# A change to a kernel

A Trainium2 kernel in Tile for eight cores. Each change is traced through the code before it is run; then its result is given, and at the end why.

## The inputs

From the reference program:

~~~python
kernel_name = 'mk_macaron_d1_jaxref_r8_aeec90'
_drawn_inputs = setup_float32
def setup_float32(seed: int=0):
    np.random.seed(seed)
    _w = jnp.asarray
    def _L0_attn_setup():
        import jax, jax.numpy as jnp
        import numpy as np
        B, L, D, P = (4, 512, 128, 32)
        EPS = 1e-08
        def _feature_map(x):
            return jax.nn.elu(x) + 1.0
        key = jax.random.key(0)
        kx, kq, kk, kv, kp = jax.random.split(key, 5)
        x = jax.random.normal(kx, (B, L, D), dtype=jnp.float32)
        scale = 1.0 / np.sqrt(D)
        Wq = jax.random.uniform(kq, (D, D), jnp.float32, -scale, scale)
        Wk = jax.random.uniform(kk, (D, D), jnp.float32, -scale, scale)
        Wv = jax.random.uniform(kv, (D, D), jnp.float32, -scale, scale)
        g = jax.random.normal(kp, (D, P), dtype=jnp.float32)
        proj, _ = jnp.linalg.qr(g, mode='reduced')
        return {'x': x, 'Wq': Wq, 'Wk': Wk, 'Wv': Wv, 'proj': proj}
    _L0_attn_in = _L0_attn_setup()
    def _L0_ffn_setup():
        import jax, jax.numpy as jnp
        import numpy as np
        D_MODEL = 128
        D_FF = 512
        N_EXPERTS = 4
        key = jax.random.key(0)
        ks = jax.random.split(key, 8)
        s_in = 1.0 / np.sqrt(D_MODEL)
        s_ff = 1.0 / np.sqrt(D_FF)
        x = jax.random.normal(ks[0], (4, 256, D_MODEL), dtype=jnp.float32)
        W1 = jax.random.uniform(ks[1], (N_EXPERTS, D_MODEL, D_FF), jnp.float32, -s_in, s_in)
        b1 = jax.random.uniform(ks[2], (N_EXPERTS, D_FF), jnp.float32, -s_in, s_in)
        W2 = jax.random.uniform(ks[3], (N_EXPERTS, D_FF, D_MODEL), jnp.float32, -s_ff, s_ff)
        b2 = jax.random.uniform(ks[4], (N_EXPERTS, D_MODEL), jnp.float32, -s_ff, s_ff)
        Wg = jax.random.uniform(ks[5], (D_MODEL, N_EXPERTS), jnp.float32, -s_in, s_in)
        bg = jax.random.uniform(ks[6], (N_EXPERTS,), jnp.float32, -s_in, s_in)
        return {'x': x, 'W1': W1, 'b1': b1, 'W2': W2, 'b2': b2, 'Wg': Wg, 'bg': bg}
    _L0_ffn_in = _L0_ffn_setup()
    _d = {'L0_attn_x': _L0_attn_in['x'], 'L0_attn_Wq': _L0_attn_in['Wq'], 'L0_attn_Wk': _L0_attn_in['Wk'], 'L0_attn_Wv': _L0_attn_in['Wv'], 'L0_attn_proj': _L0_attn_in['proj'], 'L0_ffn_W1': _L0_ffn_in['W1'], 'L0_ffn_b1': _L0_ffn_in['b1'], 'L0_ffn_W2': _L0_ffn_in['W2'], 'L0_ffn_b2': _L0_ffn_in['b2'], 'L0_ffn_Wg': _L0_ffn_in['Wg'], 'L0_ffn_bg': _L0_ffn_in['bg']}
    _x0 = _d['L0_attn_x']
    _d['L0_attn_x'] = jax.random.normal(jax.random.fold_in(jax.random.key(0), 1), (2, 2048, 128), dtype=_x0.dtype)
    del _x0
    return _d
def setup_float32(seed=0):
    import zlib
    import numpy as np
    out = dict(_drawn_inputs(seed))
    spreads = {}
    factors = {}
    for name, (base, spread) in spreads.items():
        noise = np.random.default_rng([zlib.crc32(name.encode()), seed]).standard_normal(out[name].shape)
        drawn = base * np.exp(spread * noise) if base else spread * noise
        out[name] = jnp.asarray(drawn.astype(out[name].dtype))
    for name, factor in factors.items():
        out[name] = (out[name] * factor).astype(out[name].dtype)
    return out
def setup_inputs():
    return {k: jnp.asarray(v).astype(jnp.bfloat16) for k, v in setup_float32(0).items()}
~~~

## The kernel

This version passes the check below.

~~~python
import numpy as np
import ml_dtypes
from concourse import bass, mybir
BF = mybir.dt.bfloat16
F32 = mybir.dt.float32
ALU = mybir.AluOpType
ACT = mybir.ActivationFunctionType
AX = mybir.AxisListType
PS = bass.MemoryType.PSUM
def input_shard_spec():
    return {"L0_attn_x": (None, ("core_a", "core_b", "hbm"), None)}
def _tables():
    ident = np.eye(128, dtype=np.float32)
    cen = np.eye(128, dtype=np.float32)
    cen[127, :] = -1.0
    cen[:, 127] = 0.0
    return np.concatenate([ident, cen], axis=1).astype(ml_dtypes.bfloat16)
def kernel(tc, ins, outs):
    nc = tc.nc
    out = outs[0]
    V, S, G, T = nc.vector, nc.scalar, nc.gpsimd, nc.tensor
    groups = [list(range(8))]
    with (
        tc.tile_pool(name="const", bufs=1) as cp,
        tc.tile_pool(name="work", bufs=2) as wp,
        tc.tile_pool(name="ps_h", bufs=2, space=PS) as ph,
        tc.tile_pool(name="ps_y", bufs=1, space=PS) as py,
    ):
        ybank = [py.tile([128, 512], F32, name=f"ybank{i}") for i in range(2)]
        mbank = [py.tile([128, 512], F32, name=f"mbank{i}") for i in range(2)]
        ctr = {"y": 0, "m": 0}
        def pmt(dt=F32):
            h = mbank[ctr["m"] % 2]
            ctr["m"] += 1
            return h[:] if dt == F32 else h[:].bitcast(BF)
        def yt():
            ctr["y"] += 1
            return ybank[ctr["y"] % 2][:, 0:256].rearrange("p (c d) -> p c d", c=2)
        tab_d = nc.inline_tensor(_tables(), name="tables")
        xin = cp.tile([128, 2, 2, 128], BF, name="xin")
        nc.sync.dma_start(out=xin[:], in_=ins["L0_attn_x"][:, :, :].rearrange("b (p c) d -> p b c d", c=2))
        tab = cp.tile([128, 256], BF, name="tab")
        nc.sync.dma_start(out=tab[:], in_=tab_d[:, :])
        ident, cen = tab[:, 0:128], tab[:, 128:256]
        w1 = [cp.tile([128, 2, 512], BF, name=f"w1_{i}") for i in range(2)]
        w1p = cp.tile([128, 4, 512], BF, name="w1p")
        for i in range(2):
            nc.sync.dma_start(out=w1[i][:], in_=ins["L0_ffn_W1"][2 * i : 2 * i + 2].rearrange("e d f -> d e f"))
        wsrc = cp.tile([128, 512], BF, name="wsrc")
        V.memset(wsrc[:], 0.0)
        actw = cp.tile([128, 8], F32, name="actw")
        S.activation(actw[:], wsrc[:, 0:8], ACT.Gelu)
        wgh = cp.tile([128, 2, 4], BF, name="wgh")
        V.memset(wgh[:], 0.0)
        xnT = [cp.tile([128, 256], BF, name=f"xnT{i}") for i in range(2)]
        for i in range(2):
            V.memset(xnT[i][:], 1.0)
        row0 = cp.tile([128, 128], BF, name="row0")
        V.memset(row0[:], 0.0)
        V.memset(row0[0:1], 1.0)
        b2r = cp.tile([128, 4, 128], BF, name="b2r")
        V.memset(b2r[:], 0.0)
        G.dma_start(out=w1p[127:128], in_=ins["L0_ffn_b1"][:, :].unsqueeze(0))
        wg = cp.tile([128, 4], BF, name="wg")
        nc.sync.dma_start(out=wg[:], in_=ins["L0_ffn_Wg"][:, :])
        nc.sync.dma_start(out=wgh[127:128, 0, :], in_=ins["L0_ffn_bg"][:].unsqueeze(0))
        w2 = [cp.tile([128, 2, 4, 128], BF, name=f"w2_{i}") for i in range(2)]
        nc.sync.dma_start(out=w2[0][:], in_=ins["L0_ffn_W2"][0:2].rearrange("e (p c) d -> p e c d", c=4))
        nc.sync.dma_start(out=b2r[0:1], in_=ins["L0_ffn_b2"][:, :].unsqueeze(0))
        nc.sync.dma_start(out=w2[1][:], in_=ins["L0_ffn_W2"][2:4].rearrange("e (p c) d -> p e c d", c=4))
        proj = cp.tile([128, 32], BF, name="proj")
        nc.sync.dma_start(out=proj[:], in_=ins["L0_attn_proj"][:, :])
        wqkv = cp.tile([128, 3, 128], BF, name="wqkv")
        for i, nm in enumerate(("Wk", "Wq", "Wv")):
            nc.sync.dma_start(out=wqkv[:, i], in_=ins["L0_attn_" + nm][:, :])
        mhalf = cp.tile([128, 2], F32, name="mhalf")
        G.memset(mhalf[:], -0.5)
        kfp = [cp.tile([128, 2, 128], BF, name=f"kfp{i}") for i in range(2)]
        for i in range(2):
            G.memset(kfp[i][:], 0.0)
        def warm(n, cols=512):
            p = ph.tile([128, 1024], F32, name="ph")
            for _ in range(n):
                T.matmul(p[:, 0:cols], lhsT=wsrc[:, 0:128], rhs=wsrc[:, 0:cols], start=True, stop=True)
        def stats(x):
            st = wp.tile([128, 2, 6], F32, name="st")
            mv = wp.tile([128, 2, 2], F32, name="mv")
            for c in range(2):
                V.bn_stats(st[:, c], x[:, c])
            for c in range(2):
                V.bn_aggr(mv[:, c], st[:, c])
            rs = wp.tile([128, 2], F32, name="rs")
            ve = wp.tile([128, 2], F32, name="ve")
            G.tensor_scalar(ve[:], mv[:, :, 1], 1e-5, None, ALU.add)
            G.tensor_tensor(rs[:], ve[:], mhalf[:], ALU.pow)
            return mv, rs
        def apply(x, mv, rs):
            xn = wp.tile([128, 2, 128], BF, name="xn")
            for c in range(2):
                V.tensor_scalar(xn[:, c], x[:, c], mv[:, c, 0:1], rs[:, c : c + 1], ALU.subtract, ALU.mult)
            return xn
        def transposed(xn):
            pt = pmt(BF)
            for c in range(2):
                T.transpose(pt[:, c * 128 : (c + 1) * 128], xn[:, c], ident)
            return pt[:, 0:256]
        def evac_xnT(b, pt):
            V.tensor_copy(xnT[b][0:127], pt[0:127])
        gs = {}
        def W1(b, e):
            hp = ph.tile([128, 1024], F32, name="ph")
            for fc in range(4):
                T.matmul(hp[:, fc * 256 : (fc + 1) * 256], lhsT=w1p[:, e, fc::4], rhs=xnT[b][:], start=True, stop=True)
            g = wp.tile([128, 4, 256], BF, name=f"g{e}")
            S.activation(g[:].rearrange("p a b -> p (a b)"), hp[:], ACT.Gelu)
            gs[b, e] = g
        def gate(b):
            xT = xnT[b]
            lg = pmt()
            for c in range(2):
                for k in range(2):
                    T.matmul(lg[:, c * 4 : c * 4 + 4], lhsT=xT[:, c * 128 : (c + 1) * 128], rhs=wgh[:, k], start=(k == 0), stop=(k == 1))
            lv = lg[:, 0:8].rearrange("p (c e) -> p c e", c=2)
            mx = wp.tile([128, 2], F32, name="mx")
            V.tensor_reduce(mx[:], lv, AX.X, ALU.max)
            m1 = wp.tile([128, 2, 4], F32, name="m1")
            V.tensor_tensor(m1[:], lv, mx[:].unsqueeze(2).broadcast_to([128, 2, 4]), ALU.is_ge)
            n = wp.tile([128, 2, 2], F32, name="n")
            G.tensor_scalar(n[:], m1[:, :, 1:3], -1.0, 1.0, ALU.mult, ALU.add)
            P = wp.tile([128, 2, 4], F32, name="P")
            G.memset(P[:, :, 0:1], 0.5)
            G.tensor_scalar(P[:, :, 1:2], m1[:, :, 0:1], -0.5, 0.5, ALU.mult, ALU.add)
            G.tensor_tensor(P[:, :, 2:3], P[:, :, 1:2], n[:, :, 0:1], ALU.mult)
            G.tensor_tensor(P[:, :, 3:4], P[:, :, 2:3], n[:, :, 1:2], ALU.mult)
            m = wp.tile([128, 2, 4], F32, name="m")
            G.tensor_tensor(m[:], m1[:], P[:], ALU.mult)
            return m
        def W2(b, e):
            yp = yt()
            g = gs[b, e]
            T.matmul(yp, lhsT=row0[:], rhs=b2r[:, e].unsqueeze(1).broadcast_to([128, 2, 128]), start=True, stop=False, skip_group_check=True)
            for c in range(2):
                for fc in range(4):
                    T.matmul(
                        yp[:, c],
                        lhsT=g[:, fc, c * 128 : (c + 1) * 128],
                        rhs=w2[e // 2][:, e % 2, fc],
                        start=False,
                        stop=(c == 1 and fc == 3),
                        skip_group_check=True,
                    )
            return yp
        def comb(yp, e, m, acc, y):
            for c in range(2):
                V.scalar_tensor_tensor(y[:, c], yp[:, c], m[:, c, e : e + 1], acc[:, c], ALU.mult, ALU.add)
        def subm(x, mv):
            xc = wp.tile([128, 2, 128], BF, name="xc")
            for c in range(2):
                V.tensor_scalar(xc[:, c], x[:, c], mv[:, c, 0:1], None, ALU.subtract)
            return xc
        def qkv(pt):
            xT = wp.tile([128, 256], BF, name="xTa")
            V.tensor_copy(xT[:], pt)
            pp = ph.tile([128, 1024], F32, name="ph")
            for c in range(2):
                T.matmul(pp[:, c * 64 : c * 64 + 64], lhsT=xT[:, c * 128 : (c + 1) * 128], rhs=wall[:, 0:64], start=True, stop=True)
            for c in range(2):
                T.matmul(pp[:, 512 + c * 128 : 640 + c * 128], lhsT=xT[:, c * 128 : (c + 1) * 128], rhs=wall[:, 64:192], start=True, stop=True)
            return pp
        def feat_h(pp, rs):
            hs = wp.tile([128, 2, 64], F32, name="hs")
            V.tensor_tensor(hs[:], pp[:, 0:128].rearrange("p (c k) -> p c k", c=2), rs[:].unsqueeze(2).broadcast_to([128, 2, 64]), ALU.mult)
            ek = wp.tile([128, 2, 64], F32, name="ek")
            S.activation(ek[:], hs[:], ACT.Exp)
            rl = wp.tile([128, 2, 64], F32, name="rl")
            V.tensor_scalar(rl[:], hs[:], 0.0, None, ALU.max)
            return ek, rl
        def feat_k(b, ek, rl):
            V.scalar_tensor_tensor(kfp[b][:, :, 0:32], ek[:, :, 0:32], 1.0, rl[:, :, 0:32], ALU.min, ALU.add)
        def vals(pp, rs):
            v = wp.tile([128, 2, 128], BF, name="v")
            for c in range(2):
                S.mul(v[:, c], pp[:, 512 + c * 128 : 640 + c * 128], rs[:, c : c + 1])
            return v
        def kvmm(b, v):
            kv = pmt()
            for c in range(2):
                T.matmul(kv[:, 0:128], lhsT=kfp[b][:, c], rhs=v[:, c], start=(c == 0), stop=(c == 1))
            return kv
        def kvsend(b, kv):
            kvs = wp.tile([32, 128], BF, name="kvs")
            V.tensor_copy(kvs[:], kv[0:32, 0:128])
            with tc.collective(replica_groups=groups, shared_outs=[every[b][:]], sems=1, stream=f"kv{b}") as cc:
                (recv,) = cc.sems
                inc = cc.remote_dma_broadcast_einops(every[b][:], kvs[:], remote_sem=recv, repeat="R (h p) f -> S (R p) h f", sizes={"h": 2})
                cc.wait_inc(recv, inc, acquire=[every[b][:]])
        def qfeat1(ek, rl):
            qf = wp.tile([128, 2, 32], F32, name="qf")
            V.scalar_tensor_tensor(qf[:], ek[:, :, 32:64], 1.0, rl[:, :, 32:64], ALU.min, ALU.add)
            return qf
        def qfeat2(qf):
            z = wp.tile([128, 2], F32, name="z")
            V.tensor_reduce(z[:], qf[:], AX.X, ALU.add)
            return z
        def qfeat3(z):
            V.tensor_scalar(z[:], z[:], 1e-8, None, ALU.add)
            V.reciprocal(z[:], z[:])
        def qfeat4(qf, z):
            qz = wp.tile([128, 2, 32], BF, name="qz")
            V.tensor_tensor(qz[:], qf[:], z[:].unsqueeze(2).broadcast_to([128, 2, 32]), ALU.mult)
            qr = wp.tile([128, 4, 8, 16], BF, name="qr")
            V.tensor_copy(qr[:], qz[:].rearrange("p c (h k) -> p (c h) k", h=2).unsqueeze(2).broadcast_to([128, 4, 8, 16]))
            return qr
        def qtrans(qz):
            qT = wp.tile([128, 4, 128], BF, name="qT")
            pt = pmt(BF)
            for c in range(2):
                for h in range(2):
                    i = 2 * c + h
                    T.transpose(
                        pt[:, i * 128 : i * 128 + 128],
                        qz[:, i].rearrange("p r k -> p (r k)"),
                        ident,
                    )
            S.copy(qT[:].rearrange("p a b -> p (a b)"), pt[:, 0:512])
            return qT
        def attn_num(b, qT):
            nm = pmt()
            for c in range(2):
                for h in range(2):
                    T.matmul(nm[:, c * 128 : c * 128 + 128], lhsT=qT[:, 2 * c + h], rhs=every[b][:, h], start=(h == 0), stop=(h == 1))
            return nm[:, 0:256]
        def attn_add(nm, x, y):
            V.tensor_tensor(y[:].rearrange("p a b -> p (a b)"), nm, x[:].rearrange("p a b -> p (a b)"), ALU.add)
        def send_out(b):
            with tc.collective(replica_groups=groups, shared_outs=[gat[b][:]], sems=1, stream=f"out{b}") as cc:
                (recv,) = cc.sems
                inc = cc.remote_dma_broadcast_einops(gat[b][:], x3[b][:].rearrange("p c d -> p (c d)"), remote_sem=recv, repeat="R p f -> S p R f")
                cc.wait_inc(recv, inc, acquire=[gat[b][:]])
            nc.sync.dma_start(out=out[b].rearrange("(r p c) d -> p r (c d)", r=8, c=2), in_=gat[b][:])
        x1 = [cp.tile([128, 2, 128], F32, name=f"x1_{b}") for b in range(2)]
        x2 = [cp.tile([128, 2, 128], F32, name=f"x2_{b}") for b in range(2)]
        x3 = [cp.tile([128, 2, 128], BF, name=f"x3_{b}") for b in range(2)]
        every = [cp.tile([128, 2, 128], BF, name=f"every{b}") for b in range(2)]
        gat = [cp.tile([128, 8, 256], BF, name=f"gat{b}") for b in range(2)]
        wall = cp.tile([128, 192], BF, name="wall")
        def center(i):
            pw = ph.tile([128, 1024], F32, name="ph")
            for k in range(2):
                T.matmul(pw[:, k * 512 : k * 512 + 512], lhsT=cen, rhs=w1[i][:, k], start=True, stop=True)
            return pw
        def fill(n):
            for _ in range(n):
                T.matmul(ybank[0][:, 256:512], lhsT=wsrc[:, 0:128], rhs=wsrc[:, 0:256], start=True, stop=True)
        def body():
            warm(6)
            mv0, rs0 = stats(xin[:, 0])
            mv1, rs1 = stats(xin[:, 1])
            pw = center(0)
            for k in range(2):
                S.copy(w1p[0:127, k], pw[0:127, k * 512 : k * 512 + 512])
            xn0 = apply(xin[:, 0], mv0, rs0)
            pw = center(1)
            S.copy(w1p[0:127, 2], pw[0:127, 0:512])
            pt0 = transposed(xn0)
            evac_xnT(0, pt0)
            V.tensor_copy(w1p[0:127, 3], pw[0:127, 512:1024])
            xn1 = apply(xin[:, 1], mv1, rs1)
            W1(0, 0)
            pg = pmt()
            T.matmul(pg[:, 0:4], lhsT=cen, rhs=wg[:], start=True, stop=True)
            V.tensor_copy(wgh[0:127, 0], pg[0:127, 0:4])
            V.tensor_tensor(wgh[0:127, 1], pg[0:127, 0:4], wgh[0:127, 0], ALU.subtract)
            W1(0, 1)
            m0 = gate(0)
            pt1 = transposed(xn1)
            evac_xnT(1, pt1)
            W1(0, 2)
            y = W2(0, 0)
            comb(y, 0, m0, xin[:, 0], x1[0])
            m1 = gate(1)
            W1(0, 3)
            pq = pmt()
            for i in range(2):
                T.matmul(pq[:, i * 32 : i * 32 + 32], lhsT=wqkv[:, i], rhs=proj[:], start=True, stop=True)
            V.tensor_copy(wall[:, 0:64], pq[:, 0:64])
            pv = pmt(BF)
            T.transpose(pv[:, 0:128], wqkv[:, 2], ident)
            V.tensor_copy(wall[:, 64:192], pv[:, 0:128])
            y = W2(0, 1)
            comb(y, 1, m0, x1[0], x1[0])
            W1(1, 0)
            y = W2(0, 2)
            comb(y, 2, m0, x1[0], x1[0])
            W1(1, 1)
            y = W2(0, 3)
            comb(y, 3, m0, x1[0], x1[0])
            W1(1, 2)
            mv, rsA = stats(x1[0])
            xc = subm(x1[0], mv)
            y = W2(1, 0)
            W1(1, 3)
            pt = transposed(xc)
            comb(y, 0, m1, xin[:, 1], x1[1])
            y1 = W2(1, 1)
            pp = qkv(pt)
            comb(y1, 1, m1, x1[1], x1[1])
            ek, rl = feat_h(pp, rsA)
            v = vals(pp, rsA)
            y2 = W2(1, 2)
            y3 = W2(1, 3)
            feat_k(0, ek, rl)
            qf = qfeat1(ek, rl)
            comb(y2, 2, m1, x1[1], x1[1])
            z = qfeat2(qf)
            kv = kvmm(0, v)
            kvsend(0, kv)
            comb(y3, 3, m1, x1[1], x1[1])
            qfeat3(z)
            mv, rsB = stats(x1[1])
            qz = qfeat4(qf, z)
            xc = subm(x1[1], mv)
            fill(4)
            qT0 = qtrans(qz)
            fill(4)
            pt = transposed(xc)
            fill(2)
            pp = qkv(pt)
            fill(2)
            ek, rl = feat_h(pp, rsB)
            v = vals(pp, rsB)
            nm = attn_num(0, qT0)
            attn_add(nm, x1[0], x2[0])
            fill(4)
            feat_k(1, ek, rl)
            qf = qfeat1(ek, rl)
            mv, rsC = stats(x2[0])
            kv = kvmm(1, v)
            kvsend(1, kv)
            fill(6)
            z = qfeat2(qf)
            qfeat3(z)
            qz = qfeat4(qf, z)
            qT1 = qtrans(qz)
            xn = apply(x2[0], mv, rsC)
            fill(6)
            pt = transposed(xn)
            evac_xnT(0, pt)
            W1(0, 0)
            m0 = gate(0)
            W1(0, 1)
            nm = attn_num(1, qT1)
            attn_add(nm, x1[1], x2[1])
            mv, rsD = stats(x2[1])
            y = W2(0, 0)
            comb(y, 0, m0, x2[0], x2[0])
            W1(0, 2)
            xn = apply(x2[1], mv, rsD)
            y = W2(0, 1)
            pt = transposed(xn)
            evac_xnT(1, pt)
            comb(y, 1, m0, x2[0], x2[0])
            W1(0, 3)
            y = W2(0, 2)
            comb(y, 2, m0, x2[0], x2[0])
            W1(1, 0)
            y = W2(0, 3)
            m1 = gate(1)
            comb(y, 3, m0, x2[0], x3[0])
            W1(1, 1)
            y = W2(1, 0)
            send_out(0)
            comb(y, 0, m1, x2[1], x2[1])
            W1(1, 2)
            y = W2(1, 1)
            comb(y, 1, m1, x2[1], x2[1])
            W1(1, 3)
            y = W2(1, 2)
            comb(y, 2, m1, x2[1], x2[1])
            y = W2(1, 3)
            comb(y, 3, m1, x2[1], x3[1])
            send_out(1)
        E = mybir.EngineType
        with tc.manual_schedule(engines={E.PE, E.DVE, E.Activation, E.Pool}):
            body()
~~~

## The check

Each version is built for the chip and then run in the instruction-level simulator with its race detector on. The run must end, and the outputs must be finite and agree with the reference within bounds. A version can fail by a data race, a semaphore race, a deadlock, NaN or inf, wrong values, a read of memory that it has not written, or a refusal by the build. The simulator fills memory that was never written with NaN and refuses most reads of bytes that still belong to an earlier tile. Tile gives a tile its slot at its first write; tiles of one tag take their slots in the order in which the code first writes them, while other ready work may be reordered; a deadlock over slots is found when the kernel is built.

## Change 1, to the kernel above

~~~diff
--- before.py
+++ after.py
@@ -1,6 +1,7 @@
 import numpy as np
 import ml_dtypes
 from concourse import bass, mybir
+from concourse.libnrt import TRN2_NUM_CORES_PER_NODE, PhysicalAddress, get_dma_mask_from_physical, logical_to_physical_core_id
 BF = mybir.dt.bfloat16
 F32 = mybir.dt.float32
 ALU = mybir.AluOpType
@@ -190,10 +191,8 @@
         def kvsend(b, kv):
             kvs = wp.tile([32, 128], BF, name="kvs")
             V.tensor_copy(kvs[:], kv[0:32, 0:128])
-            with tc.collective(replica_groups=groups, shared_outs=[every[b][:]], sems=1, stream=f"kv{b}") as cc:
-                (recv,) = cc.sems
-                inc = cc.remote_dma_broadcast_einops(every[b][:], kvs[:], remote_sem=recv, repeat="R (h p) f -> S (R p) h f", sizes={"h": 2})
-                cc.wait_inc(recv, inc, acquire=[every[b][:]])
+            inc = cc.remote_dma_broadcast_einops(every[b][:], kvs[:], remote_sem=cc.sems[b], repeat="R (h p) f -> S (R p) h f", sizes={"h": 2})
+            cc.wait_inc(cc.sems[b], inc, acquire=[every[b][:]])
         def qfeat1(ek, rl):
             qf = wp.tile([128, 2, 32], F32, name="qf")
             V.scalar_tensor_tensor(qf[:], ek[:, :, 32:64], 1.0, rl[:, :, 32:64], ALU.min, ALU.add)
@@ -233,10 +232,16 @@
         def attn_add(nm, x, y):
             V.tensor_tensor(y[:].rearrange("p a b -> p (a b)"), nm, x[:].rearrange("p a b -> p (a b)"), ALU.add)
         def send_out(b):
-            with tc.collective(replica_groups=groups, shared_outs=[gat[b][:]], sems=1, stream=f"out{b}") as cc:
-                (recv,) = cc.sems
-                inc = cc.remote_dma_broadcast_einops(gat[b][:], x3[b][:].rearrange("p c d -> p (c d)"), remote_sem=recv, repeat="R p f -> S p R f")
-                cc.wait_inc(recv, inc, acquire=[gat[b][:]])
+            src = x3[b][:].rearrange("p c d -> p (c d)")
+            for arm in tc.SwitchCoreId([mybir.EngineType.Pool], n=narms):
+                rank = arm.logical % 8
+                ps = arm.pa.phys
+                pd = logical_to_physical_core_id(arm.logical - rank, arm.node_id_4, trn_type="TRN2")
+                pa = PhysicalAddress.from_phys(pd)
+                mask = get_dma_mask_from_physical(ps, pd)
+                cc.remote_dma(gat[b][:, rank], src, remote_sem=cc.sems[2 + b], pid=pa.pnc, routing_id=pa.rid, dma_engine_mask=mask)
+                if rank == 0:
+                    cc.wait_inc(cc.sems[2 + b], total, acquire=[gat[b][:]])
             nc.sync.dma_start(out=out[b].rearrange("(r p c) d -> p r (c d)", r=8, c=2), in_=gat[b][:])
         x1 = [cp.tile([128, 2, 128], F32, name=f"x1_{b}") for b in range(2)]
         x2 = [cp.tile([128, 2, 128], F32, name=f"x2_{b}") for b in range(2)]
@@ -381,5 +386,13 @@
             comb(y, 3, m1, x2[1], x3[1])
             send_out(1)
         E = mybir.EngineType
-        with tc.manual_schedule(engines={E.PE, E.DVE, E.Activation, E.Pool}):
+        narms = 4 * TRN2_NUM_CORES_PER_NODE
+        total = 0
+        for r in range(8):
+            total += bin(get_dma_mask_from_physical(r, 0)).count("1")
+        shared = [t[:] for t in (*every, *gat)]
+        with (
+            tc.manual_schedule(engines={E.PE, E.DVE, E.Activation, E.Pool}),
+            tc.collective(replica_groups=groups, shared_outs=shared, sems=4) as cc,
+        ):
             body()
~~~

### Trace

1. The diff, hunk by hunk.
   - The import adds core-id and DMA-mask helpers.
   - `kvsend` loses its own collective and uses `cc.sems[b]`, into `every[b]`.
   - `send_out` replaces the broadcast into `gat[b]` with a switch over core ids on Pool. Each arm has one `cc.remote_dma` into `gat[b][:, rank]`, on `cc.sems[2 + b]`, and a wait only where `rank == 0`.
   - The tail computes `narms` and `total`, and opens one collective with four semaphores around `body()`, sharing both `every` tiles and both `gat` tiles.

2. Names. `cc` is read in `kvsend` and `send_out` as a closure over the enclosing function. It is bound by `as cc` before `body()` is called. `narms` and `total` are assigned before that `with` as well. No name is read unbound.

3. Semaphores. `sems=4` gives indices 0 to 3. `kvsend(0)` uses 0, `kvsend(1)` uses 1, `send_out(0)` uses 2 and `send_out(1)` uses 3. Each is waited for once, with the count of one transfer round. Could one round's increments meet another's wait? The Trainium skill's DMA page warns that two DMAs in flight on one semaphore let a wait pass early. Here the two batches have separate semaphores. The eight senders of one batch share one, but the wait is for the full sum, so no partial set satisfies it if the sum is right.

4. The sum. `total` adds the popcount of `get_dma_mask_from_physical(r, 0)` for r = 0 to 7. An arm's own mask is `get_dma_mask_from_physical(ps, pd)`, with `pd` the physical id of logical core `arm.logical - rank`. For logical 0 to 7, rank 0 gives pd from logical 0, and rank 7 also gives logical 0. If the mapping permutes ids inside the chip, the summands could be those of another destination. The mask function is not printed, so equality of popcounts for a permuted chip cannot be shown. No line shows a disagreement either.

5. Early remote writes. One ready handshake now covers `every` and `gat` from the start. Could a peer write `every[0]` while its owner still uses it? `every[b]` is read by `attn_num(b, ...)`, once per b, and is written only by the one `kvsend(b)`. `gat[b]` is written only by one `send_out(b)` and read only by the output DMA after it. No buffer is reused, so a single readiness signal suffices.

6. Sources of the sends. `kvs` has two slots in `wp` and two writes, so the second does not recycle the first. `x3[b]` is a `cp` tile with its own name, written only by the last `comb` of its batch: `comb(y, 3, m0, x2[0], x3[0])` precedes `send_out(0)`, and `x3[1]` likewise precedes `send_out(1)`. The source is 128 partitions by 256 bf16, and `gat[b][:, rank]` is 128 by 256. The shapes match.

7. Deadlock. On core 0 Pool waits for all eight sends of batch 0 inside `send_out(0)`. Do the peers need anything from core 0 after that point in order to send? Their last need is core 0's `kvsend(1)`, which stands earlier in core 0's order. Ranks 1 to 7 have no wait in `send_out`. No cycle forms.

8. Who fills `gat` on each core? Before the change, `repeat="R p f -> S p R f"` put all eight shards on every core, and every core executed `cc.wait_inc(recv, inc, acquire=[gat[b][:]])`. In the new code, take logical 0: rank 0, destination itself, column 0, with a wait. Take logical 3: rank 3, `pd` from logical 3 - 3 = 0, so its shard lands in column 3 of core 0's `gat`. Logical 7: `pd` again from logical 0, column 7 of core 0. Core 0's `gat` receives columns 0 to 7, all 2048 elements per partition. Cores 1 to 7 are no arm's destination, so their `gat[0]` and `gat[1]` receive nothing.

9. Who reads `gat` on each core? `nc.sync.dma_start(out=out[b]..., in_=gat[b][:])` stands outside the arm loop and has no test on rank. Core 3 executes it too, over 128 partitions by 8 by 256. Does any other line write `gat` on core 3? `gat` is created in `cp` and appears only in `send_out` and in `shared`; no memset touches it. The listing in `shared_outs` announces remote writers; no line of it stores bytes. So seven cores copy never-written SBUF, which the check fills with NaN, into all of their `out`.

10. Could that be harmless? It would be so if only core 0's `out` were compared. The kernel declares `input_shard_spec` and nothing for outputs, and the lines that collect outputs are left out. The design of the passing code, where each core gathers everything, fits a replicated output but does not prove that it is needed. The shape of the change fits an output taken from the first core.

11. Core 0 alone. The wait on the full count carries `acquire=[gat[b][:]]`, and the output DMA follows it. Full semaphore counts mean data landed, as the Trainium skill's DMA page states, so core 0's output is right if `total` is right.

12. Weighing. Order, slots and semaphores close on the printed lines, apart from the unseen mask popcounts. The one fact certain on every schedule is that cores 1 to 7 copy unwritten `gat` to `out`. It shows as NaN in an output if those copies are examined. If only core 0 counts, the version passes, with the `total` wait as its riskiest line. The forecast is NaN in outputs, with considerable room left for a pass.

Verdict before the run: it produces NaN or inf (chance of passing: 42 in 100).

### Result

The version read memory that it had not written, or went out of bounds.

~~~text
concourse.bass_interp.WorkerFailure: Worker process crashed during simulation: 2 (exit code 1), 3 (exit code 1), 4 (exit code 1), 5 (exit code 1), 6 (exit code 1), 7 (exit code 1), 8 (exit code 1)
Worker 2 raised RuntimeError: Attempt to read data for sbuf tensor gat0_163 (id: 34) accessed memory that's uninitialized
(The other workers' errors are in this exception's `raised`, and on stderr.)
~~~

## Trying a fix

Step 9 found this fault. Workers 2 to 8 stop, and worker 2's message names `gat0_163`: its `gat[0]`, read by the unconditional output DMA. A repair must confine that DMA to rank 0's arm, on Pool, the switch's only engine; the gather to core 0 stays.

~~~diff
--- before.py
+++ after.py
@@ -243,5 +243,5 @@
                 if rank == 0:
                     cc.wait_inc(cc.sems[2 + b], total, acquire=[gat[b][:]])
-            nc.sync.dma_start(out=out[b].rearrange("(r p c) d -> p r (c d)", r=8, c=2), in_=gat[b][:])
+                    G.dma_start(out=out[b].rearrange("(r p c) d -> p r (c d)", r=8, c=2), in_=gat[b][:])
         x1 = [cp.tile([128, 2, 128], F32, name=f"x1_{b}") for b in range(2)]
         x2 = [cp.tile([128, 2, 128], F32, name=f"x2_{b}") for b in range(2)]
~~~

Ranks 1 to 7 no longer read `gat`, and rank 0's DMA reads all eight columns after waiting for `total`. Pool on core 0 may stall there, but every peer's batch-0 send needs only earlier transfers, so no cycle forms. The new risk is that `out` stays unwritten on seven cores, which fails if the check examines them. The unseen mask counts could also disagree with `total`. Taking the output from core 0 seems the likelier design. Chance of passing: 73 in 100.

The patched version passed the check.

The pass confirms that, with the DMA in the rank-0 arm, no core reads unwritten `gat` and core 0's `out` is right; the patched version was not run on a chip. "Taking the output from core 0 seems the likelier design" guessed at left-out lines; the pass fits it. The patch cures the fault and keeps the gather to core 0. The try's "A repair must confine that DMA" is too strict: a write of `gat` on every core before the collective opens would also end the refused read. It gives up Sync as the issuer: on core 0, batch 1's Pool send now stands behind batch 0's output DMA and its wait.

## Why change 1 failed

The rule comes from the check and the message: a `dma_start`'s read of never-written SBUF is refused, on whichever core it happens. Before the change, `repeat="R p f -> S p R f"` wrote all eight columns of `gat[b]` on every core, and `acquire=[gat[b][:]]` made each core's output DMA wait for them.

No run shows what a chip would copy from `gat` on the seven other cores in the failing version. Core 0's result is not touched by this fault, so only the checker objects.

The trace in hindsight. Steps 8 and 9 decided it and found the real cause.

Step 12, "It shows as NaN in an output", is false: the simulator stopped at the read of `gat0_163`, before any output was compared. Step 9's "seven cores copy never-written SBUF" ends the same way, in a refused read.

Step 7, "On core 0 Pool waits for all eight sends", is false of that version: `cc.wait_inc` by default executes nothing and holds no engine; later accesses to `gat[b]` on that core wait. Its "Ranks 1 to 7 have no wait in `send_out`" is false too: their output DMA stands after the join of the arms, so it waits for the largest count over the arms, and the join pads the count of the other arms up to that. No cycle comes of either.

Step 10 guessed about unprinted collection lines. The patched version passes although seven cores write nothing to `out`, so their output evidently does not enter the comparison. Step 10's "It would be so if only core 0's `out` were compared" and step 12's "If only core 0 counts, the version passes" are false all the same: the read is refused on those seven cores, whichever outputs are compared.

Step 4 left the popcounts open. The failure did not test them; the patched version keeps `total` as it was and passes, so the sum served in that simulated run. Other placements of the cores remain untested.

To carry over. When a broadcast to all cores becomes a push to one, check each later read of the receiving buffer on the cores that are no longer destinations: without a guard or an earlier write there, the simulator refuses most such reads, a DMA's among them.
